# A change to a kernel

A Trainium2 kernel in raw Bass. Each change is traced through the code before it is run; then its result is given, and at the end why.

## The inputs

From the reference program:

~~~python
kernel_name = 'mk_conv_seq_d2_conv_nhwc256_r4_d6868b'
~~~

The reference program's inputs, by name, type and shape:

~~~text
x: float32 [1, 64, 64, 64]
L0_conv_sin_i: float32 [1, 64, 16]
L0_conv_cos_i: float32 [1, 64, 16]
L0_conv_sin_j: float32 [1, 64, 16]
L0_conv_cos_j: float32 [1, 64, 16]
L0_conv_gia: float32 [64]
L0_conv_bia: float32 [64]
L0_conv_gib: float32 [64]
L0_conv_bib: float32 [64]
L0_conv_Wq_i: float32 [64, 64]
L0_conv_Wkv_i: float32 [64, 128]
L0_conv_Wo_i: float32 [64, 64]
L0_conv_bo_i: float32 [64]
L0_conv_gja: float32 [64]
L0_conv_bja: float32 [64]
L0_conv_gjb: float32 [64]
L0_conv_bjb: float32 [64]
L0_conv_Wq_j: float32 [64, 64]
L0_conv_Wkv_j: float32 [64, 128]
L0_conv_Wo_j: float32 [64, 64]
L0_conv_bo_j: float32 [64]
L1_conv_ln1_w: float32 [64]
L1_conv_ln1_b: float32 [64]
L1_conv_in_proj_w: float32 [328, 64]
L1_conv_conv_w: float32 [192, 4]
L1_conv_conv_b: float32 [192]
L1_conv_dt_bias: float32 [8]
L1_conv_A_log: float32 [8]
L1_conv_D_param: float32 [8]
L1_conv_ssm_norm_w: float32 [128]
L1_conv_out_proj_w: float32 [64, 128]
L1_conv_ff_g: float32 [64]
L1_conv_ff_v: float32 [64, 64]
L1_conv_ff_b: float32 [64]
L1_conv_ln2_w: float32 [64]
L1_conv_ln2_b: float32 [64]
L1_conv_fc1_g: float32 [64]
L1_conv_fc1_v: float32 [64, 64]
L1_conv_fc1_b: float32 [64]
L1_conv_fc2_g: float32 [64]
L1_conv_fc2_v: float32 [64, 64]
L1_conv_fc2_b: float32 [64]
~~~

## The kernel

This version passes the check below. Parts that the changes do not touch are left out, as marked.

~~~python
from contextlib import ExitStack
import numpy as np
import concourse.bass as bass
from concourse import mybir
F32 = mybir.dt.float32
ALU = mybir.AluOpType
ACT = mybir.ActivationFunctionType
AX = mybir.AxisListType.X
P = 128
GRID = 64
DIM = 64
HEADS, HD = 4, 16
SSM_H, SSM_P, STATE = 8, 16, 32
INNER = SSM_H * SSM_P
LN_EPS = 1e-5
TILES = GRID // 2
CT = 8
CHUNKS = TILES // CT
# ... lines 19 to 25 stand in the diff
              cos_i=CW, sin_i=CW, w_xbc=INNER + 2 * STATE, tap_a=INNER + 2 * STATE, tap_b=INNER + 2 * STATE,
              w_dt=SSM_H, w_z=2 * P, w_out=2 * P, norm_w=2 * P, ff_vt=DIM, fc1_vt=P, fc2_vt=P,
              ff_v=DIM, fc1_v=DIM, fc2_v=DIM, conv_bx=INNER, dt_bias=SSM_H, a_log=SSM_H, d_par=SSM_H)
COLS = dict(ga_j=1, ba_j=1, gb_j=1, bb_j=1, ga_i=1, ba_i=1, gb_i=1, bb_i=1, bo_j=1, bo_i=1, ln1_w=1,
            ln1_b=1, ln2_w=1, ln2_b=1, ff_g=1, ff_b=1, fc1_g=1, fc1_b=1, fc2_g=1, fc2_b=1, conv_bbc=1)
def offsets(widths):
    at, out = 0, {}
    for name, w in widths.items():
# ... lines 34 to 50 stand in the diff
        elif n == 3:
            a, b, c = [], [("k", 3)], [("bo", 0)]
# ... lines 53 to 59 stand in the diff
        c += [("ut", q) for q in range(CHUNKS) if UT_STEP[q] == n]
        c += [("xt", q) for q in range(CHUNKS) if XT_STEP[q] == n]
        c += [("xp", k) for k, at in enumerate(XP_STEP) if at == n]
        steps[n] = (a, b, c)
    return steps
GROUPS = ((0, 8), (8, 16), (16, 24), (24, 28), (28, 32))
SQUARE_STEP = (20, 22, 27, 31, 33)
PROJ_STEP = (22, 24, 29, 32, 34)
NORM_STEP = (25, 27, 32, 35, 37)
MLP_STEPS = ((28, 29, 30), (28, 30, 31), (36, 37, 38), (37, 38, 39), (38, 39, 40))
TAIL_STEP = 33
# ... lines 71 to 77 stand in the diff
    steps = {m: [] for m in range(SSM_STEPS)}
    for m in range(TILES // 2 - len(XP_STEP)):
        steps[m].append(("xp", len(XP_STEP) + m))
    for c in range(1, CHUNKS):
        steps[CT * (c - 1) + 2].append(("bc", c))
        steps[CT * (c - 1) + 4].append(("z0", c))
        steps[CT * (c - 1) + 5].append(("z1", c))
    for o in range(len(GROUPS)):
        steps[PROJ_STEP[o]] += [("ms", o), ("op", o)]
        steps[PROJ_STEP[o] + 1].append(("yo", o))
    for o in range(len(GROUPS)):
        for kind, at in zip(("f1", "f2", "fo"), MLP_STEPS[o]):
            steps[at].append((kind, o))
        steps[NORM_STEP[o]].append(("ht", o))
    return before, steps
def ring_plan(order, tail_at, scan_at):
    side, before, held, turn = [], [], [None, None, None], 0
    for r, use in enumerate(order[:tail_at + 2]):
        kind = use[0]
        if use in (("q", 0), ("k", 1)):
            banks = ()
        elif kind in ("k", "q", "v"):
            banks = (0, 1)
        elif kind in ("xr", "wo", "yt", "fold", "bo"):
# ... lines 102 to 106 left out
        before.append([u for u in dict.fromkeys(held[b] for b in banks) if u])
# ... lines 108 to 110 left out
def build(nc, x, consts, params, cols, out):
# ... lines 112 to 122 left out
    x_v = x.rearrange("o (u t i) j c -> t i j (o u) c", t=2, i=2)
    x_rows = x.rearrange("o i (h j) c -> h (o i) (j c)", h=2)
    out_v = out.rearrange("o (u t i) j c -> t i j (o u) c", t=2, i=2)
    turned = nc.dram_tensor("attention_j_turned", (GRID, GRID, DIM), F32, kind="Internal").ap()
    turned_w = turned.rearrange("i (m g a k) c -> a m g i k c", m=2, g=CHUNKS, a=2)
    turned_r = turned.rearrange("(u t i) j c -> t i j u c", t=2, i=2)
    with ExitStack() as ctx:
        def sb(name, shape, where=ctx):
            return where.enter_context(nc.sbuf_tensor(name, shape, F32))
        def sem(name):
            return ctx.enter_context(nc.semaphore(name))
        ring = ctx.enter_context(nc.psum_tensor("ring", [P, 3 * CW], F32))
        score = ctx.enter_context(nc.psum_tensor("score", [P, 2 * CW], F32))
        p_turn = ctx.enter_context(nc.psum_tensor("p_turn", [P, 2 * CW], F32))
        oz = ctx.enter_context(nc.psum_tensor("oz", [P, CW], F32))
        RING = [ring[:, CW * b:CW * b + CW] for b in range(3)]
        SCORE, PT = ([t[:, CW * b:CW * b + CW] for b in range(2)] for t in (score, p_turn))
# ... lines 140 to 148 left out
        def cst(name):
            return c_sb[:, co[name][0]:co[name][1]]
# ... lines 151 to 155 left out
        x_tok = sb("x_tok", [P, 16, 2 * DIM])
        back = sb("back", [P, 16, 2 * DIM])
# ... lines 158 to 165 left out
        y_t = sb("y_t", [P, 2, CHUNKS, CW])
# ... lines 167 to 188 left out
        q_rot = sb("q_rot", [P, 2, CW], att)
        k_bd = sb("k_bd", [P, 2, 2, CW], att)
        v_bd = sb("v_bd", [P, 2, CT * HEADS, 2 * HD], att)
# ... lines 192 to 195 left out
        z_log = sb("z_log", [P, 2, CW // 2], att)
        z_inv = sb("z_inv", [P, 2, CW // 2], att)
        o_t = sb("o_t", [P, 2, CW], att)
        wo_b = sb("wo_b", [P, CW], att)
        wo_e = sb("wo_e", [P, CW], att)
        rot_cos = sb("rot_cos", [P, 2, CW], att)
        rot_sin = sb("rot_sin", [P, 2, CW], att)
        rot_swap = sb("rot_swap", [P, 2, CW], att)
        k_rot = sb("k_rot", [P, CW], att)
        spare = sb("spare", [P, CW], att)
        y_tok = sb("y_tok", [P, CHUNKS, CW], att)
# ... lines 207 to 209 left out
        b_c = sb("b_c", [P, 2, CW], ssm)
        b_s = sb("b_s", [2 * STATE, 2, CW], ssm)
        c_s = sb("c_s", [2 * STATE, 2, CW], ssm)
        z_s = sb("z_s", [P, 2, 2, CT, GRID], ssm)
# ... lines 214 to 219 left out
        y_g = sb("y_g", [P, CHUNKS, 2, CT, GRID], ssm)
        u2 = sb("u2", [P, CHUNKS, CW], ssm)
# ... lines 222 to 225 left out
        dt_tmp = y_t[:, 0, 0:3, :].rearrange("p a n -> p (a n)")[:, 0:5 * TILES * SSM_H].rearrange("p (k n) -> p k n", k=5)
        xth = [ap.rearrange("p (t n) -> p t n", t=4) for ap in (y_t[:, 1, 0, :], y_t[:, 0, 3, :])]
        y_sq = y_t[:, 0, 0:2, :]
        y_n, y_o = y_t[:, 0, 2, :], y_t[:, 0, 3, :]
        flat_back = [back[:, 4 * k:4 * k + 4, :].rearrange("p u n -> p (u n)") for k in range(4)]
        h_t, f_1 = flat_back[0:2], flat_back[2:4]
        rms_r, z_th, f_2, rms_l = y_t[:, 1, 0, :], y_t[:, 1, 1:3, :], y_t[:, 1, 1:3, :], y_t[:, 1, 3, :]
# ... lines 233 to 236 left out
        turned_out = sem("turned_out")
        out_done = sem("out_done")
        eps_set = sem("eps_set")
        v_zeroed = sem("v_zeroed")
# ... lines 241 to 246 stand in the diff
        taps_ready = sem("taps_ready")
        out_scaled = sem("out_scaled")
        out_folded = sem("out_folded")
        w_out_ready = sem("w_out_ready")
# ... lines 251 to 262 left out
        ln_centred = sem("ln_centred")
# ... lines 264 to 273 left out
        k_added = sem("k_added")
        k_ready = sem("k_ready")
# ... lines 276 to 334 left out
        x_in = sem("x_in")
        back_in = [sem(f"back_in{q}") for q in range(CHUNKS)]
# ... lines 337 to 367 left out
        def x_of(layer, q):
            return x_tok[:, 4 * q:4 * q + 4, :].rearrange("p u n -> p (u n)")
        def groups(ap):
            return ap.rearrange("p (a c) -> p a c", c=DIM)
# ... lines 372 to 378 left out
        def middle(use):
            return pair_of(use)[:, CW // 2:3 * CW // 2]
        def half_of(use, r):
            return pair_of(use)[:, CW // 2 * (r + 1):CW // 2 * (r + 2)]
        def outer_half(use, r):
            return pair_of(use)[:, 3 * CW // 2 * r:3 * CW // 2 * r + CW // 2]
        def outer(use):
            return pair_of(use)[:, 0:2 * CW].rearrange("p (x n) -> p x n", x=4)[:, 0:4:3, :]
        def weight(ap, d, name):
            return ap[:, DIM * WEIGHTS[d][name]:DIM * WEIGHTS[d][name] + DIM]
        def bias_at(d, name):
            at = BIASES[d] + WEIGHTS[d][name]
            return b_att[:, at:at + 1]
# ... lines 392 to 401 left out
        def wide(ap, n=CT):
# ... lines 403 to 405 left out
        HALVES = [(tau, ip) for tau in range(2) for ip in range(2)]
        def part_of(tile, q, tau, ip):
            return tile[64 * tau:64 * tau + 64, 4 * q:4 * q + 4, DIM * ip:DIM * ip + DIM]
        def store(eng, o, tau):
            first, end = GROUPS[o]
            for ip in range(2):
                eng.dma_start(out_v[tau, ip, :, first // 2:end // 2],
                              x_tok[64 * tau:64 * tau + 64, first // 2:end // 2, DIM * ip:DIM * ip + DIM]).then_inc(out_done, 16)
        @block.sync
        def _(sp):
            first, late = po["wqkv_i"][0], po["cos_i"][0]
            for a in range(CHUNKS):
                sp.dma_start(x_rows_of(a)[0:64, :], x_rows[0, :, CW * a:CW * a + CW]).then_inc(xa_in[a], 16)
                if a == 0:
                    sp.dma_start(p_sb[:, :first], params[:, :first]).then_inc(params_in, 16)
                    sp.dma_start(l_sb[:, :], cols).then_inc(cols_in, 16)
            sp.dma_start(p_sb[:, first:late], params[:, first:late]).then_inc(mid_in, 16)
            sp.dma_start(p_sb[:, late:], params[:, late:]).then_inc(late_in, 16)
            def swap(g, slot):
                sp.wait_ge(rotated, 4 * g + 2 * slot + 2)
# ... lines 426 to 450 stand in the diff
                for dst, half, shift in ((ut_a, 1, 1), (ut_b, 0, 2), (ut_b, 1, 3)):
                    for m in range(2):
                        src = u2[64 * m:64 * m + 64, q, :].rearrange("p (t j) -> p t j", j=GRID)
                        sp.dma_start(dst[64 * half:64 * half + 64, CT * q:CT * q + CT, m, shift:GRID],
                                     src[:, :, 0:GRID - shift]).then_inc(ut_in[q], 16)
            for o in range(len(GROUPS)):
                sp.wait_ge(o_added, o + 1)
                store(sp, o, 0)
                if o < CHUNKS - 2:
                    store(sp, o, 1)
            sp.wait_ge(out_done, 64 * len(GROUPS))
        @block.tensor
        def _(pe):
            def mm(dst, lhsT, rhs, start=True, stop=True):
                return pe.matmul(dst, lhsT, rhs, start=start, stop=stop, skip_group_check=True)
            def turn(dst, src, n=4):
# ... lines 467 to 472 stand in the diff
                w = par("wqkv_" + "ji"[d])
                for name in WEIGHTS[d]:
                    at = BIASES[d] + WEIGHTS[d][name]
                    b = col(("ba_" if name in ("q", "qs") else "bb_") + "ji"[d])
                    for m in range(2 if name != "v" else 0):
                        rows = slice(64 * m, 64 * m + 64)
                        last = mm(oz[rows, at:at + 1], weight(w, d, name)[rows, :], b[rows, :])
                if d == 1:
                    for e in range(2):
                        at = BIASES[e] + WEIGHTS[e]["v"]
# ... lines 483 to 488 stand in the diff
                tail = 2 + len(DEC)
                if r >= tail_at + tail:
                    drained(pe, order[r - tail])
# ... lines 492 to 497 left out
            def att_use(use):
# ... lines 499 to 510 left out
                if kind in ("q", "k"):
                    for r in range(2):
                        for a in range(2):
                            last = mm(half_of(use, r)[64 * a:64 * a + 64, :], weight(w_att[d][64 * r:64 * r + 64, :], d, kind),
                                      xn_cols(d, c, r, a))
                    if g == 0:
                        for r in range(2):
                            for a in range(2):
                                last = mm(outer_half(use, r)[64 * a:64 * a + 64, :],
                                          weight(w_att[d][64 * r:64 * r + 64, :], d, kind + "s"), xn_cols(d, c, r, a))
                elif kind == "v" and d == 0:
                    for k in range(2):
                        for a in range(2):
                            for u in range(2):
                                last = mm(half_of(use, u)[:, DIM * (2 * k + a):DIM * (2 * k + a) + DIM],
                                          xn_cols(0, c, u, a)[:, P * k:P * k + P], weight(w_att[d][64 * u:64 * u + 64, :], d, "v"))
                elif kind == "v":
                    for u in range(2):
                        for k in range(2):
                            for a in range(2):
                                for m in range(2):
                                    for r in range(2):
                                        row = 64 * m + 32 * r
                                        last = mm(half_of(use, u)[row:row + 32, DIM * (2 * k + a):DIM * (2 * k + a) + DIM],
                                                  xn_i[64 * r:64 * r + 64, 16 * c + 8 * u + 4 * k + 2 * a + m, :],
                                                  weight(w_att[d][64 * r:64 * r + 64, :], d, "v"))
                elif kind == "xr":
                    pe.wait_ge(ln_done, g + 1)
                    last = turn(dst, xhat[:, g % 2, :])
                elif kind == "bo":
                    pe.wait_ge(mid_in, 16)
                    pe.wait_ge(bias_here, 2)
                    for d in range(2):
                        at = BIASES[d] + WEIGHTS[d]["v"]
                        last = mm(dst[:, d:d + 1], par("wo_" + "ji"[d]), b_att[:, at:at + 1])
                elif kind == "wo":
                    pe.wait_ge(o_ready, 2 * g + 2)
                    pe.wait_ge(mid_in, 16)
                    last = mm(dst[:, :], par("wo_j" if d == 0 else "wo_i"), o_t[:, g % 2, :])
# ... lines 550 to 560 left out
            def ssm_use(use):
                kind, c = use
                dst = take(use)
                if kind == "xt":
                    pe.wait_ge(y_ready, CHUNKS + c + 1)
                    last = turn(dst, y_t[:, 1, c, :])
# ... lines 567 to 569 left out
                elif kind == "bc":
                    pe.wait_ge(ut_in[c], 96)
                    pe.wait_ge(ut_here, 2 * c + 2)
                    for half, (w, u) in enumerate(((w_bca, ut_a), (w_bcb, ut_b))):
                        for part in range(2):
                            for m in range(2):
                                row = 64 * part + 32 * m
                                last = mm(dst[row:row + 32, :], w[:, STATE * part:STATE * part + STATE],
                                          u[:, CT * c:CT * c + CT, m, :], start=half == 0, stop=half == 1)
                elif kind in ("z0", "z1"):
                    hh = int(kind[1])
                    last = mm(dst[:, :], par("w_z")[:, P * hh:P * hh + P], u2[:, c, :])
                elif kind == "xp":
                    pe.wait_ge(ut_in[2 * c // CT], 96)
                    pe.wait_ge(ut_here, 2 * (2 * c // CT) + 2)
                    pe.wait_ge(taps_ready, 5)
                    for k in range(2):
                        t, w = 2 * c + k, INNER + SSM_H
                        mm(dst[:, w * k:w * k + INNER], ut_b[:, t, :, :].rearrange("p s j -> p (s j)"), w_xb[:, :],
                           start=True, stop=False)
                        last = mm(dst[:, w * k:w * k + w], ut_a[:, t, :, :].rearrange("p s j -> p (s j)"), w_xdt[:, :],
                                  start=False, stop=True)
                elif kind == "ms":
# ... lines 593 to 597 left out
                    for hh in range(1 if c < CHUNKS - 1 else 2):
                        last = mm(dst[:, 0:w.stop - w.start], cst("mean_bd"), y_sq[:, hh, w], start=hh == 0,
                                  stop=c < CHUNKS - 1 or hh == 1)
                elif kind == "op":
                    w = in_chunk(c)
                    pe.wait_ge(gated, GROUPS[c][1] // 4)
                    for hh in range(2):
                        last = mm(dst[:, 0:w.stop - w.start], w_ofd[:, hh, :, :].rearrange("p s c -> p (s c)"),
                                  y_g[:, GROUPS[c][0] // CT, hh, :, :].rearrange("p t j -> p (t j)")[:, w], start=hh == 0, stop=hh == 1)
# ... lines 607 to 612 left out
                elif kind == "f1":
                    w = in_chunk(c)
                    pe.wait_ge(h_ready, c + 1)
                    last = mm(dst[:, 0:w.stop - w.start], par("fc1_vt"), h_t[side(c)][:, w])
                elif kind == "f2":
                    w = in_chunk(c)
                    pe.wait_ge(f1_ready, c + 1)
                    last = mm(dst[:, 0:w.stop - w.start], par("fc2_vt"), f_1[side(c)][:, w])
                elif kind == "fo":
                    pe.wait_ge(f2_ready, c + 1)
                    last = turn(dst, f_2[:, side(c), in_chunk(c)], (GROUPS[c][1] - GROUPS[c][0]) // 2)
# ... lines 624 to 632 stand in the diff
                    g, u = divmod(n, 2)
                    if u == 0:
                        pe.wait_ge(q_ready, g + 1)
                        pe.wait_ge(k_ready, 2 * g + 2)
                    if n >= 1:
                        pe.wait_ge(s_centred, n)
                    for k in range(2):
                        for m in range(2):
                            at = CW // 2 * u + P * k + GRID * m
                            for a in range(2):
                                for hp in range(2):
                                    rows = slice(64 * a + 32 * hp, 64 * a + 32 * hp + 32)
                                    dst = SCORE[hp][64 * a:64 * a + 64, 256 * k:256 * k + 256]
                                    last = mm(dst.rearrange("p (r m j) -> p m r j", r=2, m=2)[:, m], q_rot[rows, g % 2, at:at + GRID],
                                              k_bd[rows, g % 2, :, at:at + GRID])
                    last.then_inc(scored, 1)
                for use in att_slots[n][0]:
                    att_use(use)
                if 1 <= n <= UNITS:
# ... lines 652 to 655 left out
                    for hp in range(2):
                        if e >= 1:
                            pe.wait_ge(p_copied, 2 * e + hp - 1)
                        turn(PT[hp], prob[:, e % 2, 4 * hp:4 * hp + 4, :].rearrange("p k n -> p (k n)")).then_inc(p_turned, 1)
                for use in att_slots[n][1]:
                    att_use(use)
                if 1 <= n <= UNITS:
# ... lines 663 to 669 left out
                    else:
                        pe.wait_ge(bias_here, 2)
                    pts = prob_t[:, e % 2, :, :].rearrange("p (hp k r) n -> p hp r k n", hp=2, k=2)
                    for k in range(2):
                        for a in range(2):
                            for h in range(HEADS):
                                mm(OUT[32 * h:32 * h + 32, P * k + GRID * a:P * k + GRID * a + GRID],
                                   v_bd[:, g % 2, 16 * u + 8 * k + 4 * a + h, :], pts[:, h // 2, h % 2, k, GRID * a:GRID * a + GRID])
                    for h in range(HEADS):
                        last = mm(OUT_Z[32 * h:32 * h + 32, :], cst("v_mask"), pts[:, h // 2, h % 2, :, :])
                    last.then_inc(av_done, 1)
                for use in att_slots[n][2]:
                    att_use(use)
            for use in ssm_before:
                ssm_use(use)
            for m in range(SSM_STEPS):
                if m < TILES:
# ... lines 687 to 689 left out
                    mm(DEC[m % LAPS][:, :], cst("later"), a_msk[:, m % LAPS, :, :].rearrange("p h t -> p (h t)"))\
                        .then_inc(decayed, 1)
                e = m - 2
                if 0 <= e < TILES:
# ... lines 694 to 701 left out
                    for hh in range(2):
                        at = P * (e % 4) + GRID * hh
# ... lines 704 to 711 left out
                if m < TILES and m % 4 == 0:
# ... lines 713 to 720 left out
                    for t in range(4):
                        at = GRID * ((m + t) % CT)
# ... lines 723 to 744 left out
        def ln_mean(v, m):
# ... lines 746 to 749 left out
            v.tensor_scalar(ln_n[:, m, 0:n], ln_s[:, m, 0:n], -1.0 / DIM, None, ALU.mult).then_inc(ln_negmean, 1)
        def ln_centre(v, m):
# ... lines 752 to 754 left out
            v.tensor_tensor(groups(cen[:, m % 2, 0:w]), groups(src), deep(ln_n[:, m, 0:n], DIM), ALU.add).then_inc(ln_centred, 1)
        def ln_scalar_a(a, m):
            n, w = ln_shape(m)
            a.wait_ge(ln_centred, m + 1)
# ... lines 759 to 761 left out
        def ln_vector_b(v, m):
            n, w = ln_shape(m)
            v.wait_ge(ln_squared, m + 1)
            v.tensor_reduce(ln_v[:, m, 0:n], groups(sqr[:, m % 2, 0:w]), AX, ALU.add).then_inc(ln_var, 1)
        def ln_scalar_b(a, m):
            n, w = ln_shape(m)
            a.wait_ge(ln_var, m + 1)
            a.activation(ln_l[:, m, 0:n], ln_v[:, m, 0:n], ACT.Ln, bias=eps_col[:, 0:1], scale=1.0 / DIM).then_inc(ln_log, 1)
            a.wait_ge(ln_log, m + 1)
            a.activation(ln_r[:, m, 0:n], ln_l[:, m, 0:n], ACT.Exp, scale=-0.5).then_inc(ln_rstd, 1)
        def ln_vector_c(v, m):
            n, w = ln_shape(m)
            v.wait_ge(ln_rstd, m + 1)
            if m >= 2:
                wait_ln_turned(v, m - 2)
            v.tensor_tensor(groups(xhat[:, m % 2, 0:w]), groups(cen[:, m % 2, 0:w]), deep(ln_r[:, m, 0:n], DIM), ALU.mult)\
                .then_inc(ln_done, 1)
        def k_sum(engine, g):
# ... lines 780 to 783 left out
            engine.tensor_tensor(in_order(d, k_rot[:, :]), as_made(d, rot_cos[:, 0, :]), as_made(d, rot_swap[:, 0, :]),
                                 ALU.add if g else ALU.subtract)\
                .then_inc(k_added, 1)
# ... lines 787 to 791 left out
            engine.tensor_tensor(in_order(d, q_rot[:, g % 2, :]), as_made(d, rot_cos[:, 1, :]), as_made(d, rot_swap[:, 1, :]),
                                 ALU.add if g else ALU.subtract)\
                .then_inc(q_ready, 1)
        def k_mask(engine, g, r):
# ... lines 796 to 801 stand in the diff
            v.wait_ge(xa_in[0], 32)
            ln_vector_a(v, 0)
            ln_vector_b(v, 0)
            ln_vector_c(v, 0)
            v.wait_ge(bias_made, 1)
# ... lines 807 to 813 stand in the diff
            v.wait_ge(params_in, 16)
            def late_weights():
                v.wait_ge(late_in, 16)
# ... lines 817 to 828 left out
            def late_scales():
# ... lines 830 to 835 left out
                v.tensor_tensor(d_ident[:, :, :], wide(cst("ident2"), SSM_H), deep(d_half[:, :], GRID), ALU.mult)\
# ... lines 837 to 870 left out
            def att_use(use):
                kind, g = use
                if kind in ("k", "q"):
                    slot = ("k", "q").index(kind)
                    filled(v, use)
                    d = g // CHUNKS
                    if g >= 1:
                        v.wait_ge((k_added, q_ready)[slot], g)
                    if g >= 2:
                        v.wait_ge((k_swapped, q_swapped)[slot], 32 * (g - 1))
                    if d == 1:
                        v.wait_ge(sin_signed, 2)
                        v.wait_ge(late_in, 16)
                    bias = bias_at(d, kind)
                    v.scalar_tensor_tensor(rot_cos[:, slot, :].rearrange("p (t j) -> p t j", j=GRID),
                                           middle(use).rearrange("p (t j) -> p t j", j=GRID), bias, table_of(d, par("cos_" + "ji"[d])),
                                           ALU.add, ALU.mult).then_inc(rotated, 1)
                    if g >= 1:
                        v.scalar_tensor_tensor(rot_sin[:, slot, :].rearrange("p (t j) -> p t j", j=GRID),
                                               middle(use).rearrange("p (t j) -> p t j", j=GRID), bias, table_of(d, sin_s[d][:, 0:(GRID, CW)[d]]),
                                               ALU.add, ALU.mult).then_inc(rotated, 1)
                    else:
                        v.scalar_tensor_tensor(rot_swap[:, slot, :].rearrange("p (r n) -> p r n", r=2), outer(use),
                                               bias_at(d, kind + "s"),
                                               wide(sin_s[0][:, :], 2),
                                               ALU.add, ALU.mult).then_inc(rotated, 1)
                elif kind == "bo":
                    src = filled(v, use)
                    for d in range(2):
                        v.tensor_tensor(bo_v[:, d:d + 1], src[:, d:d + 1], col("bo_" + "ji"[d]), ALU.add).then_inc(bo_ready, 1)
                elif kind == "xt":
                    src = filled(v, use)
                    v.wait_ge(x_halved, g + 1)
                    v.scalar_tensor_tensor(x_of(0, g), src[:, :], 0.5, flat_back[g], ALU.mult, ALU.add).then_inc(x1_ready, 1)
                    v.wait_ge(x1_ready, g + 1)
                    ln_vector_a(v, CHUNKS + g)
                elif kind == "xp":
                    xp_use(g)
                elif kind == "fold":
                    src = filled(v, use)
                    for hh in range(2):
                        for s in range(2):
                            last = v.tensor_scalar(w_ofd[:, hh, s, :], src[:, DIM * hh:DIM * hh + DIM],
                                                   cst("sp_mask")[:, s:s + 1], None, ALU.mult)
                    last.then_inc(w_out_ready, 1)
            for use in att_steps[-1]:
# ... lines 917 to 925 stand in the diff
                if n < UNITS:
                    v.wait_ge(scored, n + 1)
                    sc = score[:, :].rearrange("p (h j) -> p h j", j=GRID)
                    v.tensor_reduce(s_max[:, n % 2, :], sc, AX, ALU.max).then_inc(s_maxed, 1)
                e = n - 2
                if 0 <= e < UNITS:
                    g, u = divmod(e, 2)
                    v.wait_ge(z_inverted, e + 1)
                    if u == 0 and g >= 2:
                        filled(v, ("wo", g - 2))
                    v.tensor_tensor(o_t[:, g % 2, CW // 2 * u:CW // 2 * (u + 1)], OUT, z_inv[:, e % 2, :], ALU.mult).then_inc(o_ready, 1)
# ... lines 937 to 942 left out
                if n == 1:
                    ln_vector_c(v, 2)
                    v.wait_ge(xa_in[3], 32)
                    ln_vector_a(v, 3)
                for use in att_steps[n]:
                    if use[0] in ("k", "q"):
                        att_use(use)
                if n == 0:
                    v.wait_ge(xa_in[2], 32)
                    ln_vector_a(v, 2)
                    ln_vector_b(v, 2)
                if n == 2:
                    ln_vector_b(v, 3)
                    ln_vector_c(v, 3)
                g, odd = divmod(n, 2)
                c = g - 2
                if (0 <= c < ATT_CHUNKS - 1) if odd else c == ATT_CHUNKS - 1:
                    v.wait_ge(wo_biased, c + 1)
                    v.scalar_tensor_tensor(y_t[:, c // CHUNKS, c % CHUNKS, :], wo_e[:, :], 1.0, wo_b[:, :], ALU.min, ALU.add)\
                        .then_inc(y_ready, 1)
# ... lines 963 to 969 stand in the diff
                for q in range(CHUNKS):
                    if n == XT_STEP[q] + 1:
                        ln_vector_b(v, CHUNKS + q)
                    if n == UT_STEP[q] - 1:
                        ln_vector_c(v, CHUNKS + q)
                if n == XT_STEP[0] + 1:
                    filled(v, ("v", ATT_CHUNKS - 1))
                    v.wait_ge(turned_out, 64 * CHUNKS)
# ... lines 978 to 980 left out
                if n == DT_STEP:
                    softplus_a(0)
                if n == DT_STEP + 1:
                    softplus_b(0)
                if n == DT_STEP + 2:
# ... lines 986 to 1001 left out
            def x_silu(k):
                v.wait_ge(xth_ready, k + 1)
                at = xv[:, 4 * k:4 * k + 4, :].rearrange("p t n -> p (t n)")
                v.scalar_tensor_tensor(at, xth[k % 2].rearrange("p t n -> p (t n)"), 1.0, at, ALU.add, ALU.mult)\
# ... lines 1006 to 1011 left out
            for m in range(SSM_STEPS):
# ... lines 1013 to 1065 left out
                if m < TILES and m % 4 == 0:
# ... lines 1067 to 1070 left out
                    v.tensor_tensor(g_m[:, k % 2, :, :], GB[k % 2].rearrange("p (t j) -> p t j", j=GRID),
                                    wide(cst("tri_quarter"), 4), ALU.mult).then_inc(g_masked, 1)
# ... lines 1073 to 1077 left out
        def _(a):
            for q in range(CHUNKS):
                a.dma_start(x_rows_of(q)[64:128, :], x_rows[1, :, CW * q:CW * q + CW]).then_inc(xa_in[q], 16)
# ... lines 1081 to 1086 left out
            ln_scalar_b(a, 0)
            def late_weights():
# ... lines 1089 to 1093 left out
                a.activation(nrm_r[:, :], nrm_l[:, :], ACT.Exp, scale=-0.5).then_inc(nrm_rs, 1)
            def att_use(use):
                kind, g = use
                if kind == "v":
                    filled(a, use)
                    if g >= 2:
                        a.wait_ge(av_done, 2 * (g - 2) + 2)
                    else:
                        a.wait_ge(v_zeroed, 1)
                    for m in range(2):
                        rows = slice(64 * m, 64 * m + 64)
                        a.activation(v_bd[rows, g % 2, :, HD * m:HD * m + HD], middle(use)[rows, :].rearrange("p (t d) -> p t d", d=HD),
                                     ACT.Identity).then_inc(v_ready, 1)
                elif kind == "xr":
                    src = filled(a, use)
                    a.activation(xn_j[:, 4 * g:4 * g + 4, :, :].rearrange("p k h i -> p (k h i)"), src[:, :], ACT.Identity)\
                        .then_inc(xn_ready, 1)
                elif kind == "wo":
                    src = filled(a, use)
                    if g >= 1:
                        a.wait_ge(y_ready, g)
                    bias = bo_v[:, g // CHUNKS:g // CHUNKS + 1]
                    e, b = wo_e[:, :], wo_b[:, :]
                    a.wait_ge(bo_ready, 2)
                    if g >= CHUNKS:
                        src = src.rearrange("p (k r j) -> p k r j", k=CT, r=2)
                        e, b = (ap.rearrange("p (k j r) -> p k r j", k=CT, r=2) for ap in (e, b))
                    a.activation(e, src, ACT.Exp, bias=bias).then_inc(wo_exped, 1)
                    a.wait_ge(wo_exped, g + 1)
                    a.activation(b, src, ACT.Relu, bias=bias).then_inc(wo_biased, 1)
                elif kind == "ut":
                    src = filled(a, use)
                    a.wait_ge(turned_out, 64 * CHUNKS)
                    a.activation(u2[:, g, :], src[:, :], ACT.Identity, bias=col("ln1_b"), scale=col("ln1_w")).then_inc(u2_ready, 1)
                    a.wait_ge(u2_ready, g + 1)
                    for m in range(2):
                        a.activation(ut_a[0:64, CT * g:CT * g + CT, m, :],
                                     u2[64 * m:64 * m + 64, g, :].rearrange("p (t j) -> p t j", j=GRID), ACT.Identity)\
                            .then_inc(ut_here, 1)
                elif kind == "yt":
                    src = filled(a, use)
                    a.activation(y_tok[:, g, :], src[:, :], ACT.Identity).then_inc(y_turned, 1)
            def softplus_a(part):
# ... lines 1137 to 1139 left out
                a.activation(dt_fin[:, 0, cols_of], dt_tmp[:, 1, cols_of], ACT.Exp, scale=-1.0).then_inc(dt_act, 1)
            def softplus_b(part):
                cols_of = slice(SSM_H * DT_PARTS[part][0], SSM_H * DT_PARTS[part][1])
                a.wait_ge(dt_chain, 6 * part + 2)
# ... lines 1144 to 1162 stand in the diff
                    if e >= 2:
                        a.wait_ge(av_done, e - 1)
                    for hp in range(2):
                        a.wait_ge(p_turned, 2 * e + hp + 1)
                        a.activation(prob_t[:, e % 2, 4 * hp:4 * hp + 4, :].rearrange("p k n -> p (k n)"), PT[hp], ACT.Identity)\
# ... lines 1168 to 1173 stand in the diff
                        a.wait_ge(p_turned, 2 * n - 2)
                    a.activation(prob[:, n % 2, :, :].rearrange("p k n -> p (k n)"),
                                 s_cen[:, n % 2, :, :].rearrange("p h j -> p (h j)"), ACT.Exp).then_inc(exped, 1)
                if 0 <= e < UNITS:
# ... lines 1178 to 1182 left out
                    a.activation(z_inv[:, e % 2, :], z_log[:, e % 2, :], ACT.Exp, scale=-1.0).then_inc(z_inverted, 1)
                if n == 2:
                    ln_scalar_b(a, 3)
                for use in att_slots[n][2]:
                    att_use(use)
                if n == 0:
                    ln_scalar_a(a, 2)
                    ln_scalar_b(a, 2)
                if n == 1:
                    ln_scalar_a(a, 3)
                if n == FOLD_STEP:
                    late_weights()
                if n == DT_STEP:
                    softplus_a(0)
                if n == DT_STEP + 1:
                    softplus_b(0)
                for q in range(CHUNKS):
                    if n == XT_STEP[q]:
                        ln_scalar_a(a, CHUNKS + q)
                    if n == XT_STEP[q] + 1:
                        ln_scalar_b(a, CHUNKS + q)
            def bc_use(c):
# ... lines 1205 to 1207 left out
                a.activation(b_c[:, 0, :], src[:, :], ACT.Identity, bias=col("conv_bbc")).then_inc(bc_biased, 1)
                a.wait_ge(bc_biased, c + 1)
                a.activation(b_c[:, 1, :], b_c[:, 0, :], ACT.Tanh, scale=0.5).then_inc(bc_tanh, 1)
            def z_use(use):
# ... lines 1212 to 1215 left out
                a.activation(z_th[:, hh, :], src[:, :], ACT.Tanh, scale=0.5).then_inc(z_tanh, 1)
            def x_tanh(k):
# ... lines 1218 to 1220 left out
                a.activation(xth[k % 2], xv[:, 4 * k:4 * k + 4, :], ACT.Tanh, scale=0.5).then_inc(xth_ready, 1)
            def spread_x(k):
# ... lines 1223 to 1225 left out
                for s in range(2):
                    rows = slice(64 * s, 64 * s + 64)
                    a.activation(x_bd[rows, k % 2, :, :, s, :].rearrange("p t h n -> p (t h) n"),
                                 xv[rows, 4 * k:4 * k + 4, :].rearrange("p t (h n) -> p (t h) n", h=SSM_H), ACT.Identity)\
# ... lines 1230 to 1237 left out
            for m in range(SSM_STEPS):
# ... lines 1239 to 1243 left out
                for use in ssm_steps[m]:
# ... lines 1245 to 1249 left out
                    elif kind == "ms":
# ... lines 1251 to 1260 left out
                        a.activation(rms_r[:, w], rms_l[:, w], ACT.Exp, scale=-0.5).then_inc(rms_ready, 1)
                    elif kind == "ht":
                        w = in_chunk(c)
                        a.activation(h_t[side(c)][:, w], filled(a, use)[:, 0:w.stop - w.start], ACT.Identity,
                                     bias=col("ln2_b"), scale=col("ln2_w")).then_inc(h_ready, 1)
                    elif kind == "f1":
# ... lines 1267 to 1269 left out
                        a.activation(f_1[side(c)][:, w], src, ACT.Gelu, bias=col("fc1_b"), scale=nrm_g[:, 1:2]).then_inc(f1_ready, 1)
# ... lines 1271 to 1284 left out
                for o, (first, end) in enumerate(GROUPS):
                    if m == SQUARE_STEP[o]:
# ... lines 1287 to 1289 left out
                        a.activation(y_sq[:, :, in_chunk(o)],
                                     y_g[:, first // CT, :, :, :].rearrange("p h t j -> p h (t j)")[:, :, in_chunk(o)],
                                     ACT.Square).then_inc(y_squared, 1)
                    if m == NORM_STEP[o] - 1:
                        ln_scalar_b(a, 2 * CHUNKS + o)
# ... lines 1295 to 1298 left out
        def _(gp):
            gp.wait_ge(params_in, 16)
            gp.wait_ge(cols_in, 16)
            def scale_weights(d):
                n, mid, end = "ji"[d], DIM * WEIGHTS[d]["k"], DIM * len(WEIGHTS[d])
# ... lines 1304 to 1308 left out
            gp.tensor_scalar(sin_s[0][:, :].rearrange("p (t j) -> p t j", j=GRID), wide(par("sin_j"), CT // 2), cst("swap_sign"), None,
                             ALU.mult).then_inc(sin_signed, 1)
            def rotary(g):
                if g >= 2:
                    gp.wait_ge(k_ready, 2 * g)
                k_sum(gp, g)
# ... lines 1315 to 1322 stand in the diff
                gp.tensor_copy(xn_i[:, :, :].rearrange("p i (h k) -> p k h i", h=2)[:, 4 * q:4 * q + 4], xn_j[:, 4 * q:4 * q + 4, :, :])\
                    .then_inc(xi_ready, 1)
            gp.memset(v_bd[:, :, :, :], 0.0).then_inc(v_zeroed, 1)
            gp.wait_ge(mid_in, 16)
# ... lines 1327 to 1329 left out
            gp.wait_ge(k_ready, 2)
            for g in range(1, ATT_CHUNKS):
# ... lines 1332 to 1334 left out
                if g == 2:
                    gp.wait_ge(late_in, 16)
                    gp.tensor_scalar(sin_s[1][:, :], par("sin_i"), cst("swap_sign"), None, ALU.mult).then_inc(sin_signed, 1)
# ... lines 1338 to 1344 stand in the diff
                gp.tensor_tensor(quarter, quarter, x_of(0, q), ALU.add).then_inc(x_halved, 1)
            gp.wait_ge(y_ready, ATT_CHUNKS)
            gp.memset(dtx[:, :, :, :, :, :], 0.0).then_inc(ssm_zeroed, 1)
# ... lines 1348 to 1360 left out
            for m in range(SSM_STEPS):
                if m < TILES:
# ... lines 1363 to 1367 left out
                    gp.tensor_tensor(a_msk[:, m % LAPS, :, :], deep(dt_fin[:, 0, SSM_H * m:SSM_H * (m + 1)], GRID),
                                     wide(cst("tri"), SSM_H), ALU.mult).then_inc(a_masked, 1)
                    before, count = a_masked, m + 1
                for k, sp in {1: ((0, 0), (0, 1))}.get(m, (((m + 1) // 4, (m + 1) % 4),) if m >= 3 and (m + 1) % 4 < 2 else ()):
                    if k < TILES // 4:
                        gp.wait_ge(before, count)
                        scale_x(k, sp)
                        before, count = dtx_ready, 2 * k + sp + 1
# ... lines 1376 to 1381 left out
def constants():
# ... lines 1383 to 1390 left out
    put("head_mask", (pos[:, None] // HD % 2) == np.arange(2)[None, :])
# ... lines 1392 to 1398 left out
    sp = row // SSM_P % 2
    put("mean_bd", (sp[:, None] == half[None, :]) / INNER)
    put("sp_mask", sp[:, None] == np.arange(2)[None, :])
# ... lines 1402 to 1408 left out
def pack(inp):
# ... lines 1410 to 1420 left out
    for d in "ji":
# ... lines 1422 to 1427 left out
        wo = l0(f"Wo_{d}").reshape(HD, HEADS, DIM).transpose(1, 0, 2).reshape(DIM, DIM)
        put(f"wo_{d}", two(wo).reshape(2, HEADS, HD, P).transpose(1, 0, 2, 3).reshape(P, P))
        at = np.arange(GRID) if d == "j" else np.concatenate([np.tile(np.arange(r, GRID, 2), CT) for r in range(2)])
# ... lines 1431 to 1465 left out
def kernel(**inputs):
# ... lines 1467 to 1469 left out
    params, cols = pack(inp)
# ... lines 1471 to 1477 left out
~~~

## The check

Each version is built for the chip and then run in the instruction-level simulator with its race detector on. The run must end, and the outputs must be finite and agree with the reference within bounds. A version can fail by a data race, a semaphore race, a deadlock, NaN or inf, wrong values, a read of memory that it has not written, or a refusal by the build. The simulator fills memory that was never written with NaN and refuses most reads of bytes that still belong to an earlier tile. The race detector takes semaphore waits and drains, with what follows from them, as order. Queue order serves between TensorE's matmuls and transposes, except in the row-tile case below; on another engine it does not order a compute instruction's write after an earlier compute instruction's read, whatever the distance. It also counts as data races, when nothing orders them, two engines on one PSUM bank and 32-partition quadrant, reads included; two matmuls from different row tiles of one tiling mode into one bank and quadrant; and two Pool instructions in which different Q7 cores both read or both write the same 16 partitions, the cores being counted from each operand's start partition. A wait on an engine's compute instruction covers its earlier compute instructions. Most reads of SBUF or PSUM bytes last written under another tensor's name are refused, padding included.

## Change 1, to the kernel above

~~~diff
--- before.py
+++ after.py
@@ -19,7 +19,7 @@
 CW = CT * GRID
 ATT_CHUNKS = 2 * CHUNKS
 UNITS = 2 * ATT_CHUNKS
-ATT_STEPS = 26
+ATT_STEPS = 25
 CONSTS = dict(ident=P, swap_sign=1, head_mask=2, v_mask=2 * HD, tri=GRID, tri_quarter=GRID,
               later=P, ident2=GRID, mean_bd=P, sp_mask=2)
 PARAMS = dict(wqkv_j=5 * DIM, cos_j=GRID, sin_j=GRID, wqkv_i=3 * DIM, wo_j=P, wo_i=P, v_wide_j=P, v_wide_i=P,
@@ -34,17 +34,19 @@
         out[name] = (at, at + w)
         at += w
     return out, at
-FOLD_STEP = 8
+FOLD_STEP = 9
 WEIGHTS = (dict(q=0, qs=1, k=2, ks=3, v=4), dict(q=0, k=1, v=2))
 BIASES = (0, 5)
-XT_STEP = (16, 17, 18, 20)
-UT_STEP = (18, 19, 20, 22)
-XP_STEP = (19, 19, 20, 20, 21, 21, 22, 22)
+XT_STEP = (14, 16, 18, 19)
+UT_STEP = (16, 18, 20, 21)
+XP_STEP = (18, 18, 19, 19, 20, 20, 21, 21)
 def attention_uses():
-    steps = {-1: ([("xr", 0), ("k", 0), ("q", 0), ("v", 0), ("xr", 1), ("k", 1)], [], [])}
+    steps = {-1: ([("xr", 0), ("k", 0), ("q", 0), ("v", 0)], [], [])}
     for n in range(ATT_STEPS):
         g, odd = divmod(n, 2)
-        if n == 1:
+        if n == 0:
+            a, b, c = [("xr", 1), ("k", 1), ("q", 1)], [], []
+        elif n == 1:
             a, b, c = [], [], [("xr", 2), ("k", 2)]
         elif n == 2:
             a, b, c = [], [("q", 2)], [("v", 1), ("xr", 3)]
@@ -53,7 +55,7 @@
         elif odd:
             a, b, c = [("wo", g - 2)] if g - 2 < ATT_CHUNKS - 1 else [], [("k", g + 2)], []
         else:
-            a, b, c = [("wo", g - 2)] if g - 2 == ATT_CHUNKS - 1 else [], [("q", g + 1)], [("v", g), ("yt", g - 3)] if n else []
+            a, b, c = [("wo", g - 2)] if g - 2 == ATT_CHUNKS - 1 else [], [("q", g + 1)], [("v", g), ("yt", g - 3)]
         a, b, c = ([(kind, k) for kind, k in uses if 0 <= k < (CHUNKS if kind == "yt" else ATT_CHUNKS)] for uses in (a, b, c))
         if n == FOLD_STEP:
             c.append(("fold", 0))
@@ -71,7 +73,7 @@
 SSM_STEPS = 41
 LAPS = 3
 SOFTPLUS_STEP = 8
-DT_STEP = 23
+DT_STEP = 22
 DT_PARTS = ((0, 2 * len(XP_STEP)), (2 * len(XP_STEP), TILES))
 def ssm_uses():
     before = [("bc", 0), ("z0", 0), ("z1", 0)]
@@ -241,6 +243,7 @@
         sin_signed = sem("sin_signed")
         late_in = sem("late_in")
         mid_in = sem("mid_in")
+        blank_set = sem("blank_set")
         w_scaled = sem("w_scaled")
         bias_made = sem("bias_made")
         bias_here = sem("bias_here")
@@ -426,25 +429,36 @@
                 sp.wait_ge((k_added, q_ready)[slot], g)
                 for odd in range(2):
                     sp.dma_start(rot_swap[odd:P:2, slot, :], rot_sin[1 - odd:P:2, slot, :]).then_inc((k_swapped, q_swapped)[slot], 16)
+            def tokens(q):
+                for tau, ip in HALVES:
+                    sp.dma_start(part_of(x_tok, q, tau, ip), x_v[tau, ip, :, 4 * q:4 * q + 4]).then_inc(x_in, 16)
+            def turned_back(g):
+                sp.wait_ge(turned_out, 64 * g + 64)
+                for tau, ip in HALVES:
+                    for m in range(2):
+                        at = GRID // 2 * m + CT * g
+                        sp.dma_start(back[64 * tau + at:64 * tau + at + CT, :, DIM * ip:DIM * ip + DIM], turned_r[tau, ip, at:at + CT])\
+                            .then_inc(back_in[g], 16)
+            tokens(0)
+            tokens(1)
             for g in range(1, CHUNKS):
                 swap(g, 0)
                 swap(g, 1)
-            for q in range(CHUNKS):
-                for tau, ip in HALVES:
-                    sp.dma_start(part_of(x_tok, q, tau, ip), x_v[tau, ip, :, 4 * q:4 * q + 4]).then_inc(x_in, 16)
+                if g < 3:
+                    tokens(g + 1)
+            sp.wait_ge(ln_centred, CHUNKS)
             for g in range(CHUNKS):
                 swap(CHUNKS + g, 0)
                 swap(CHUNKS + g, 1)
+                if g >= 1:
+                    turned_back(g - 1)
                 sp.wait_ge(y_turned, g + 1)
                 for a in range(2):
                     for m in range(2):
                         sp.dma_start(turned_w[a, m, g],
                                      y_tok[64 * a:64 * a + 64, g, :].rearrange("p (k m c) -> p k m c", k=4, m=2)[:, :, m, :])\
                             .then_inc(turned_out, 16)
-            sp.wait_ge(turned_out, 64 * CHUNKS)
-            for q in range(CHUNKS):
-                for tau, ip in HALVES:
-                    sp.dma_start(part_of(back, q, tau, ip), turned_r[tau, ip, :, 4 * q:4 * q + 4]).then_inc(back_in[q], 16)
+            turned_back(CHUNKS - 1)
             sp.wait_ge(u_starts, 3)
             for q in range(CHUNKS):
                 sp.wait_ge(u2_ready, q + 1)
@@ -467,6 +481,11 @@
                 for k in range(n):
                     last = pe.transpose(dst[:, P * k:P * k + P], src[:, P * k:P * k + P], cst("ident"))
                 return last
+            def blank(n, cols):
+                for _ in range(n):
+                    mm(PT[1][:, 0:cols], y_t[:, 1, 3, 0:P], y_t[:, 1, 3, 0:cols])
+            pe.wait_ge(blank_set, 1)
+            blank(4, CW)
             pe.wait_ge(cols_in, 16)
             pe.wait_ge(params_in, 16)
             def biases(d):
@@ -483,6 +502,7 @@
                         last = mm(oz[:, at:at + 1], par("v_wide_" + "ji"[e])[0:64, :], col("bb_" + "ji"[e])[0:64, :])
                 last.then_inc(bias_made, 1)
             biases(0)
+            blank(2, CW)
             pe.wait_ge(ident_in, 16)
             def take(use):
                 r = ring_at[use]
@@ -624,9 +644,14 @@
                 last.then_inc(ring_filled, 1)
             for use in att_steps[-1]:
                 att_use(use)
+                if use == ("xr", 0):
+                    blank(1, CW // 2)
+                if use == ("q", 0):
+                    pe.wait_ge(mid_in, 16)
+                    pe.wait_ge(bias_here, 1)
+                    biases(1)
                 if use == ("v", 0):
-                    pe.wait_ge(mid_in, 16)
-                    biases(1)
+                    blank(1, CW)
             pe.wait_ge(consts_in, 16)
             for n in range(ATT_STEPS):
                 if n < UNITS:
@@ -796,6 +821,7 @@
             engine.tensor_scalar(k_bd[:, g % 2, r, :], k_rot[:, :], cst("head_mask")[:, r:r + 1], None, ALU.mult).then_inc(k_ready, 1)
         @block.vector
         def _(v):
+            v.memset(y_t[:, 1, 3, :], 0.0).then_inc(blank_set, 1)
             v.memset(eps_col[:, 0:1], LN_EPS)
             v.memset(eps_col[:, 1:2], 4 * LN_EPS)
             v.memset(eps_col[:, 2:3], 0.0).then_inc(eps_set, 1)
@@ -807,7 +833,6 @@
             v.tensor_copy(b_att[:, 0:4], oz[:, 0:4]).then_inc(bias_here, 1)
             v.wait_ge(xa_in[1], 32)
             ln_vector_a(v, 1)
-            ln_vector_b(v, 1)
             v.wait_ge(sin_signed, 1)
             v.wait_ge(bias_here, 1)
             v.wait_ge(consts_in, 16)
@@ -917,9 +942,10 @@
                 att_use(use)
                 if use == ("k", 0):
                     k_sum(v, 0)
-                    ln_vector_c(v, 1)
                 if use == ("q", 0):
                     q_sum(v, 0)
+            ln_vector_b(v, 1)
+            ln_vector_c(v, 1)
             v.wait_ge(bias_made, 2)
             v.tensor_copy(b_att[:, 4:8], oz[:, 4:8]).then_inc(bias_here, 1)
             for n in range(ATT_STEPS):
@@ -963,7 +989,7 @@
                 for use in att_steps[n]:
                     if use[0] not in ("k", "q"):
                         att_use(use)
-                if n == FOLD_STEP - 1:
+                if n == FOLD_STEP - 2:
                     late_weights()
                 if n == FOLD_STEP + 1:
                     late_scales()
@@ -1144,19 +1170,17 @@
                 a.activation(dt_tmp[:, 2, cols_of], dt_fin[:, 1, cols_of], ACT.Ln).then_inc(dt_act, 1)
                 a.wait_ge(dt_act, 3 * part + 2)
                 a.activation(dt_tmp[:, 4, cols_of], dt_tmp[:, 2, cols_of], ACT.Exp, scale=-1.0).then_inc(dt_act, 1)
+            def k_masks(g):
+                a.wait_ge(k_added, g + 1)
+                for r in range(2):
+                    a.activation(k_bd[:, g, r, :], k_rot[:, :], ACT.Identity, scale=cst("head_mask")[:, r:r + 1]).then_inc(k_ready, 1)
             for use in att_steps[-1]:
                 if use == ("k", 0):
                     ln_scalar_a(a, 1)
-                    ln_scalar_b(a, 1)
                     a.wait_ge(consts_in, 16)
-                    a.wait_ge(k_added, 1)
-                    for r in range(2):
-                        a.activation(k_bd[:, 0, r, :], k_rot[:, :], ACT.Identity, scale=cst("head_mask")[:, r:r + 1]).then_inc(k_ready, 1)
-                if use == ("xr", 1):
-                    att_use(use)
-                    att_use(("v", 0))
-                elif use != ("v", 0):
-                    att_use(use)
+                    k_masks(0)
+                att_use(use)
+            ln_scalar_b(a, 1)
             for n in range(ATT_STEPS):
                 e = n - 1
                 if 0 <= e < UNITS:
@@ -1168,6 +1192,8 @@
                             .then_inc(p_copied, 1)
                 for use in att_slots[n][0] + att_slots[n][1]:
                     att_use(use)
+                if n == 1:
+                    k_masks(1)
                 if n < UNITS:
                     a.wait_ge(s_centred, n + 1)
                     if n >= 2:
@@ -1315,8 +1341,8 @@
                 gp.wait_ge(k_added, g + 1)
                 if g >= 2:
                     gp.wait_ge(scored, 2 * (g - 1))
-                for r in range(2):
-                    k_mask(gp, g, r)
+                    for r in range(2):
+                        k_mask(gp, g, r)
                 q_sum(gp, g)
             def copy_xn(q):
                 gp.wait_ge(xn_ready, q + 1)
@@ -1338,7 +1364,9 @@
             gp.wait_ge(q_ready, ATT_CHUNKS)
             for q in range(CHUNKS):
                 quarter = back[:, 4 * q:4 * q + 4, :].rearrange("p u n -> p (u n)")
-                gp.wait_ge(back_in[q], 64)
+                if q == 0:
+                    for g in range(CHUNKS):
+                        gp.wait_ge(back_in[g], 128)
                 gp.tensor_scalar(quarter, quarter, 0.5, -1.0, ALU.mult, ALU.add).then_inc(halved, 1)
                 gp.wait_ge(halved, q + 1)
                 gp.wait_ge(x_in, 64 * CHUNKS)
~~~

### Trace

1. The diff, in order.
 - ATT_STEPS goes 26→25, FOLD_STEP 8→9, DT_STEP 23→22, and XT/UT/XP_STEP move earlier.
 - In `attention_uses`, `xr 1`, `k 1` and `q 1` move to step 0 slot a.
 - A semaphore `blank_set` is added.
 - SP loads `x_tok` earlier. It reads `turned` back per chunk g, with 128 per `back_in[g]`, and waits `ln_centred` 4.
 - PE adds `blank` matmuls into PT[1] and moves `biases(1)` up behind `bias_here` 1.
 - Vector adds a memset of `y_t[:, 1, 3, :]`, and `ln_vector_b/c(1)` move after the q 0 use.
 - Scalar takes the k masks for g=1, and Pool masks only g≥2.
 - Pool waits for all `back_in` before quarter 0.

2. Do the uses still cover every chunk once? Step -1 gives xr0, k0, q0, v0; step 0 gives xr1, k1, q1. Step 1 gives xr2, k2; step 2 gives q2, v1, xr3; step 3 gives k3, bo; step 4 gives q3, v2. A middle step, 9, gives wo2, k6, fold. Then k7 is at 11, q7 at 12, v7 at 14 and wo7 at 18. Vector meets k and q alternately, so `rotated` is 4 after q0, 6 after k1 and 8 after q1. SP's `4 * g + 2 * slot + 2` gives 6 and 8 for g=1, which matches.

3. Blank operands. `v.memset(y_t[:, 1, 3, :], 0.0).then_inc(blank_set, 1)` is waited on by PE before the first blank. The output is [128, 512] fp32, one bank, with start=True. The next Vector write of these bytes is attention chunk 7 at n=18, behind `wo_biased` 8, which follows from PE work after the blanks. The blanks use all 128 rows, so no second row tile of their mode enters the bank.

4. Could a blank strike a PSUM operand still being read? `ring_plan` gives `("q", 0)` and `("k", 1)` no ring banks, so they lie in score or p_turn (`pair_of` is left out). Had k 1 been in score, the earlier version would have written score 0 after only `q_ready` 1 and `k_ready` 2, neither of which covers Vector's read of k 1. So k 1 belongs to p_turn and q 0 most naturally to score. All blanks are issued before k 1's matmuls, and PE order covers that pair.

5. k 1 in p_turn against `turn(PT[hp], ...)` at n=1. Vector now reads k 1 inside step 0, apparently after `s_centred` 1, so the chain scored → s_centred → exped would no longer cover that read. Do PE's waits there contain a drain of k 1? Lines 652-655 are left out. They must hold `e`, the `exped` wait and something more, and no printed line shows the drain missing. This stays open as the main risk and cannot be made a finding.

6. `biases(1)` writes oz columns 4 to 7 while Vector copies columns 0 to 3 of the same bank. `pe.wait_ge(bias_here, 1)` follows that copy. Vector copies columns 4:8 after `bias_made` 2, and the later oz writes wait `bias_here` 2. The bank is never shared in time.

7. Startup cycle check. Scalar's step -1 does xr0, then `ln_scalar_a(a, 1)`, `k_masks(0)` on `k_added` 1, v0, and then `ln_scalar_b(a, 1)`. Vector does k0, k_sum, q0, q_sum, then `ln_vector_b(v, 1)` on `ln_squared` 2 and `ln_vector_c` on `ln_rstd` 2. Scalar's v0 needs PE's v0 and `v_zeroed`; neither needs ln 1's result. PE's xr1 at step 0 then needs `ln_done` 2. Score 0 needs only q0 and k0. No loop forms.

8. Step 1 on Scalar: `k_masks(1)` waits `k_added` 2. Pool's k_sum(1) needs the swap, which needs `rotated` 6 from Vector's step 0. Vector there waits only on PE's k 1 and q 1, which need Scalar's xr1 at step 0, before its exp. The chain runs forward.

9. `k_ready` increments: Scalar makes 1 to 4. Pool's rotary(2) begins with `gp.wait_ge(k_ready, 2 * g)` = 4, then adds 5 and 6, so the producers are ordered. That wait also protects `k_rot` from k_sum(2) while Scalar reads it. For g=1, `gp.wait_ge(k_ready, 2)` protects it. `k_bd` slot 0 is remasked after `scored` 2; for g=3 the wait is `scored` 4. The activation with a [P,1] scale is legal.

10. The read back. Writes of chunk g cover j = 32m+8g to +8 (j splits as m, g, a, k). `turned_back(g)` reads `at = 32*m + 8*g`, eight rows, the same set, into partitions 64·tau+at, the layout of the old whole load. Its wait is 64g+64, and only 64(g+1) have been issued then, so the sum needs every one. Later writes of chunk g+1 touch other j. Each `back_in[g]` gets 2·2·2·16 = 128, and Pool waits 128 for all four. If `x_rows_of`, left out, lies in `back`, `ln_centred` 4 covers the four reads.

11. `x_in`: tokens 0, 1, then 2 and 3 after swaps 1 and 2, make 256, as waited. Whether something else lies in `x_tok` early is not printed; it is a separate tensor.

12. The tail schedule. Chunks 4 to 7 of y are made at Vector steps 13, 15, 17, 18, while xt is at 14, 16, 18, 19: each is later. xt 0 needs `x_halved` 1, which needs q 7 (step 12) and y_turned 4 (step 12), both earlier. ln b and c fall at 15, 17, 19, 20, and Scalar's b at the same steps; ut at 16, 18, 20, 21 follows. xhat's reuse for m=7 waits ut 1 at 18. xp 4 at 20 needs ut 1. softplus at 22 follows xp 7 at 21, and the last step, 24, equals DT_STEP+2.

13. Vector's work at step 15 waits `filled(v, ("v", 7))`, made at PE step 14, and `turned_out` 256. Both are reachable. u2 is still held back by `turned_out` 256 before Scalar writes it. The exact overlay of u2 on attention tensors, and the ring's tail banks, are left out.

14. Fold: Vector's late weights remain at step 7, PE's fold is at 9, Scalar's at 9, Vector's scales at 10. All run forward.

15. Weighing: the counts, DRAM slices and waits all close on printed lines. The riskiest new access is k 1's read in p_turn at step 0, against the transposes at n=1, which rests on omitted lines. The riskiest printed one, the chunked read back, is closed by `sp.wait_ge(turned_out, 64 * g + 64)`. The forecast is a pass, with a PSUM race as the runner-up.

Verdict before the run: it passes the check (chance of passing: 71 in 100).

### Result

The version passed the check. It also gave the right result on a Trainium2 chip.

## Why change 1 passed

A near version failed with a data race:

~~~text
PsumBankConflict: PSUM bank conflict (core 0): PE WRITE(oz) and the earlier DVE READ(oz) both use PSUM bank 7, partitions 0-31, and nothing orders them: the earlier instruction is DVE instruction #10 and engine PE is only synchronized with DVE instructions through #9.
Prior Instruction I-2623 : DVE TensorCopy wait:S[bias_made]>=1 out=[dt.float32@b_att_set:[[8, 128], [1, 4]]] in=[dt.float32@oz_set:[[512, 128], [1, 4]]]  update:S[bias_here]++1
[cut]
~~~

From that version to this one:

~~~diff
--- before.py
+++ after.py
@@ -649,4 +649,5 @@
                 if use == ("q", 0):
                     pe.wait_ge(mid_in, 16)
+                    pe.wait_ge(bias_here, 1)
                     biases(1)
                 if use == ("v", 0):
~~~

The tightest place is the moved `biases(1)`. Its matmuls write columns 4 to 7 of `oz`. Vector's `v.tensor_copy(b_att[:, 0:4], oz[:, 0:4]).then_inc(bias_here, 1)` reads columns 0 to 3 of the same bank. Disjoint columns do not help: the PSUM page says to guard PSUM by bank and quadrant, because two engines there at once collide.

In the kernel before the change `biases(1)` stood after `v 0`. There `ring_plan` gives banks 0 and 1 to `k 0` and again to `v 0`, and no banks to `q 0`. So taking `v 0` likely waited for Vector's read of `k 0`, which follows the copy; the drain lines are left out. After `q 0` no such drain is due.

The near version lacks only `pe.wait_ge(bias_here, 1)`. Its message names the pair: the PE write to `oz`, and DVE instruction #10, the TensorCopy, in bank 7, partitions 0-31, with PE synchronized only through #9. #9 is likely the first `ln_vector_c`, awaited for `xr 0`. The added line waits for #10 itself, so no drain is needed. `mid_in` counts a load and orders nothing on Vector.

The trace in hindsight. The forecast was right. Step 6 decided it: it quotes the wait, and its columns recount correctly, though step 15 ranks other accesses as riskiest.

Step 1, "XT/UT/XP_STEP move earlier": `XT_STEP[2]` stays 18 and `UT_STEP[2]` stays 20. Step 3, "The output is [128, 512]": `blank(1, CW // 2)` writes 256 columns. Step 8, "waits only on PE's k 1 and q 1": Vector's step 0 also waits `scored` 1.

Steps 4 and 5 rest on left-out lines and a guess about where `q 0` and `k 1` lie. If `k 1` does lie in `p_turn`, the pass settles that some wait orders its read before the transposes, without showing which. Steps 10, 11 and 13 also touch left-out overlays, and no race appeared there.

To carry over. When TensorE writes are moved earlier past a ring use, check whether that use's drain was what ordered them after another engine's read of the same PSUM bank, and look for an explicit wait on that read even where the columns differ.
